# A change to a kernel

A Trainium2 kernel in raw Bass. Each change is traced through the code before it is run; then its result is given, and at the end why.

## The inputs

From the reference program:

~~~python
kernel_name = 'mk_macaron_d1_jaxref_r8_90a7e0'
_drawn_inputs = setup_inputs
def setup_inputs(seed: int=0):
    np.random.seed(seed)
    _w = jnp.asarray
    def _L0_attn_setup():
        import jax, jax.numpy as jnp
        import numpy as np
        N_HEAD = 16
        EPS = 1e-05
        ROPE_BASE = 10000.0
        key = jax.random.key(seed)
        ks = jax.random.split(key, 6)
        B, T, C = (2, 256, 128)
        s = 0.02
        return {'x': jax.random.normal(ks[0], (B, T, C), dtype=jnp.float32), 'wq': jax.random.normal(ks[1], (C, C), dtype=jnp.float32) * s, 'wk': jax.random.normal(ks[2], (C, C), dtype=jnp.float32) * s, 'wv': jax.random.normal(ks[3], (C, C), dtype=jnp.float32) * s, 'wproj': jax.random.normal(ks[4], (C, C), dtype=jnp.float32) * s, 'g_rms': jnp.ones((C // N_HEAD,), dtype=jnp.float32)}
    _L0_attn_in = _L0_attn_setup()
    def _L0_ffn_setup():
        import jax, jax.numpy as jnp
        import numpy as np
        D_MODEL, D_FF, N_EXP = (128, 512, 8)
        key = jax.random.key(seed)
        ks = jax.random.split(key, 8)
        s = lambda fan_in: 1.0 / np.sqrt(fan_in)
        x = jax.random.normal(ks[0], (4, 256, D_MODEL), dtype=jnp.float32)
        Wr = jax.random.uniform(ks[1], (N_EXP, D_MODEL), jnp.float32, -s(D_MODEL), s(D_MODEL))
        br = jax.random.uniform(ks[2], (N_EXP,), jnp.float32, -s(D_MODEL), s(D_MODEL))
        W1 = jax.random.uniform(ks[3], (N_EXP, D_FF, D_MODEL), jnp.float32, -s(D_MODEL), s(D_MODEL))
        b1 = jax.random.uniform(ks[4], (N_EXP, D_FF), jnp.float32, -s(D_MODEL), s(D_MODEL))
        W2 = jax.random.uniform(ks[5], (N_EXP, D_MODEL, D_FF), jnp.float32, -s(D_FF), s(D_FF))
        b2 = jax.random.uniform(ks[6], (N_EXP, D_MODEL), jnp.float32, -s(D_FF), s(D_FF))
        return {'x': x, 'Wr': Wr, 'br': br, 'W1': W1, 'b1': b1, 'W2': W2, 'b2': b2}
    _L0_ffn_in = _L0_ffn_setup()
    _d = {'L0_attn_x': _L0_attn_in['x'], 'L0_attn_wq': _L0_attn_in['wq'], 'L0_attn_wk': _L0_attn_in['wk'], 'L0_attn_wv': _L0_attn_in['wv'], 'L0_attn_wproj': _L0_attn_in['wproj'], 'L0_attn_g_rms': _L0_attn_in['g_rms'], 'L0_ffn_Wr': _L0_ffn_in['Wr'], 'L0_ffn_br': _L0_ffn_in['br'], 'L0_ffn_W1': _L0_ffn_in['W1'], 'L0_ffn_b1': _L0_ffn_in['b1'], 'L0_ffn_W2': _L0_ffn_in['W2'], 'L0_ffn_b2': _L0_ffn_in['b2']}
    _x0 = _d['L0_attn_x']
    _d['L0_attn_x'] = jax.random.normal(jax.random.fold_in(jax.random.key(seed), 1), (16, 256, 128), dtype=_x0.dtype)
    del _x0
    return _d
def setup_inputs(seed=0):
    import zlib
    import numpy as np
    out = dict(_drawn_inputs(seed))
    spreads = {'L0_attn_g_rms': (1.0, 0.6)}
    factors = {'L0_attn_wq': 6.196, 'L0_attn_wk': 8.0, 'L0_attn_wv': 5.443, 'L0_attn_wproj': 5.307}
    for name, (base, spread) in spreads.items():
        noise = np.random.default_rng([zlib.crc32(name.encode()), seed]).standard_normal(out[name].shape)
        drawn = base * np.exp(spread * noise) if base else spread * noise
        out[name] = jnp.asarray(drawn.astype(out[name].dtype))
    for name, factor in factors.items():
        out[name] = (out[name] * factor).astype(out[name].dtype)
    return out
~~~

## The kernel

This version passes the check below. Parts that the changes do not touch are left out, as marked.

~~~python
import concourse.bass as bass
from concourse import mybir
from contextlib import ExitStack
import numpy as np
P = 128
SEQ_TILES = 2
N_SEQ = 16
N_TILES = N_SEQ * SEQ_TILES
T = SEQ_TILES * P
N_HEAD = 16
HD = P // N_HEAD
N_EXP = 8
D_FF = 512
FC = D_FF // P
EPS = 1e-5
S_TILES = N_TILES + N_EXP - 1
CH = 4
N_CHUNK = N_TILES // CH
GH = 4
N_GRP = N_HEAD // GH
R_XS = 8
R_WS = 3
R_YS = 3
LEAD = 5
SPLIT = 3 * HD
R_QK = 8
R_V = 5
MAX_LEAD = 6
QKT_LEAD = 7
FIRST = -18
def program(nc, x, wqkvT, wpT, g_rms, wrT, br, w1T, b1, w2T, b2,
            ident, before, ones, expert_rank, tile_start, rope_cos, rope_sin, out):
    F32, F32R, I32, BF16 = mybir.dt.float32, mybir.dt.float32r, mybir.dt.int32, mybir.dt.bfloat16
    ALU, ACT, AX = mybir.AluOpType, mybir.ActivationFunctionType, mybir.AxisListType.X
    ds = bass.ds
    rows = nc.dram_tensor("rows", [N_TILES * P, 2 * P], F32).ap()
    mid = nc.dram_tensor("mid", [N_TILES * P, P], F32).ap()
    x_tiles = x.rearrange("(j p) d -> p j d", p=P)
    row_tiles = rows.rearrange("(j p) d -> p j d", p=P)
    mid_tiles = mid.rearrange("(j p) d -> p j d", p=P)
    ctx = ExitStack()
    with ctx:
        def sb(name, shape, dt=F32):
            return ctx.enter_context(nc.sbuf_tensor(name, shape, dt))
        def pb(name, shape=(P, 512), dt=F32):
            return ctx.enter_context(nc.psum_tensor(name, list(shape), dt))
        def sem(name):
            return ctx.enter_context(nc.semaphore(name))
        XX = sb("XX", [P, N_TILES, 2 * P])
        X, XN = XX[:, :, 0:P], XX[:, :, P:2 * P]
        W2 = sb("W2", [P, N_EXP * D_FF])
        B2 = sb("B2", [P, N_EXP * P])
        B1rows = sb("B1rows", [N_EXP * FC, P])
        B1T = sb("B1T", [P, N_EXP * FC])
        Wqkv = sb("Wqkv", [P, 3 * P])
        Wp = sb("Wp", [P, P])
        Wr = sb("Wr", [P, N_EXP])
        Br = sb("Br", [P, N_EXP])
        I = sb("I", [P, P])
        Before = sb("Before", [P, P])
        Ones = sb("Ones", [P, P])
        Rank = sb("Rank", [P, N_EXP])
        Start = sb("Start", [1, S_TILES])
        G8 = sb("G8", [P, HD])
        Cos = sb("Cos", [P, SEQ_TILES, HD])
        Sin = sb("Sin", [P, SEQ_TILES, HD])
        RopeA = sb("RopeA", [P, SEQ_TILES, 2, HD])
        RopeB = sb("RopeB", [P, SEQ_TILES, 2, HD])
        St = sb("St", [P, N_TILES, 6])
        Mean = sb("Mean", [P, N_TILES])
        Dm = sb("Dm", [P, N_TILES])
        Var = sb("Var", [P, N_TILES])
        LnVar = sb("LnVar", [P, N_TILES])
        NegMr = sb("NegMr", [P, N_TILES])
        Rstd = sb("Rstd", [P, N_TILES])
        XnT = sb("XnT", [P, 2, CH * P])
        Lg = sb("Lg", [P, N_TILES, N_EXP])
        Shift = sb("Shift", [P, N_TILES, N_EXP])
        WrSum = sb("WrSum", [P, N_EXP])
        Hot = sb("Hot", [P, N_TILES, N_EXP])
        Seen = sb("Seen", [P, N_TILES, N_EXP])
        Mx = sb("Mx", [P, N_TILES])
        OneCol = sb("OneCol", [P, N_TILES])
        Base = sb("Base", [P, N_EXP])
        Pad = sb("Pad", [P, N_EXP])
        PadI = sb("PadI", [P, N_EXP], I32)
        End = sb("End", [P, N_EXP])
        SlotF = sb("SlotF", [P, N_TILES])
        SlotI = sb("SlotI", [P, N_TILES], I32)
        ExpC = sb("ExpC", [1, S_TILES, N_EXP])
        ExpF = sb("ExpF", [1, S_TILES])
        ExpI = sb("ExpI", [1, S_TILES], I32)
        Mod = sb("Mod", [P, N_TILES], I32)
        Div = sb("Div", [P, N_TILES], I32)
        ModF = sb("ModF", [P, N_TILES])
        DivF = sb("DivF", [P, N_TILES])
        Col = sb("Col", [P, P], BF16)
        TileCol = sb("TileCol", [P, S_TILES], BF16)
        FromEnd = sb("FromEnd", [P, N_TILES], BF16)
        Row = sb("Row", [P, 1])
        AtCol = sb("AtCol", [P, N_TILES, P], BF16)
        AtTile = sb("AtTile", [P, N_TILES, S_TILES], BF16)
        Ids = sb("Ids", [P, N_TILES, 2, S_TILES], BF16)
        TokLo = sb("TokLo", [P, S_TILES])
        TokF = sb("TokF", [P, S_TILES])
        TokI = sb("TokI", [P, S_TILES], I32)
        Xs = sb("Xs", [P, R_XS, 2 * P])
        XsT = sb("XsT", [P, 2, P])
        Ws = sb("Ws", [P, R_WS, D_FF])
        Bs = sb("Bs", [P, 2, FC])
        HsT = sb("HsT", [P, 2, FC, P])
        Ys = sb("Ys", [P, R_YS, P])
        QkRaw = sb("QkRaw", [P, 2, 2, SEQ_TILES, P])
        Vg = sb("Vg", [P, R_V, SEQ_TILES, N_GRP, GH * 32 + HD + 1])
        Sq = sb("Sq", [P, 2, 2, SEQ_TILES, P])
        Ss = sb("Ss", [P, 2, SEQ_TILES * 2 * N_HEAD])
        Rr = sb("Rr", [P, 2, SEQ_TILES * 2 * N_HEAD])
        Rot = sb("Rot", [P, 2, 2, SEQ_TILES, P])
        RotB = sb("RotB", [P, 2, SEQ_TILES, P])
        Rn = sb("Rn", [P, 2, SEQ_TILES * 2 * N_HEAD, HD])
        Zero = sb("Zero", [P, HD])
        HL = sb("HL", [P, 2, 2, SEQ_TILES, N_HEAD, 4, HD], F32R)
# ... lines 123 to 125 left out
        Pt = sb("Pt", [P, 2, GH, SEQ_TILES, T])
        YuT = sb("YuT", [P, N_GRP, T])
        Rden = sb("Rden", [P, SEQ_TILES * N_HEAD // 2, 2])
        Yn = sb("Yn", [P, SEQ_TILES, P])
        YnT = sb("YnT", [P, T])
        PS = pb("PS", [P, 8, 512])
# ... lines 132 to 177 left out
        filled7 = sem("filled7")
        emptied7 = sem("emptied7")
        ss_sum = sem("ss_sum")
        ss_ready = sem("ss_ready")
# ... lines 182 to 196 left out
        N_ALL = N_SEQ * N_GRP
        END = N_ALL + 9
        LN = ((N_CHUNK, slice(0, N_TILES)),
# ... lines 200 to 203 left out
        ROUTE_AT = list(range(N_ALL - 6, N_ALL + 1)) + [N_ALL + 5]
        def group(m):
            return 0 <= m < N_ALL
        def seq(n, lead):
            b, r = divmod(n + lead, N_GRP)
            return b if r == 0 and 0 <= b < N_SEQ else -1
        def score_bank(m, pair):
            return 4 if pair else 0 if m % 2 and group(m + MAX_LEAD) else 2
        def max_bank(m, pair):
            return 2 * ((m + pair) % 2)
        use6, use7 = {}, {}
        for n in range(FIRST, END):
            for what, lead in (("yb", -5), ("nmaxT", 2), ("proj", -8)):
                if seq(n, lead) >= 0:
                    use7[what, seq(n, lead)] = len(use7) + 1
            if seq(n, -7) >= 0 or seq(n, 17) >= 0:
                use7["turn", n] = len(use7) + 1
            if group(n - 1) and n % 2 == 0:
                use6["yu", n // 2 - 1] = len(use6) + 1
            for what, lead in (("qkv0", 16), ("qkv1", 14)):
                if seq(n, lead) >= 0:
                    use6[what, seq(n, lead)] = len(use6) + 1
            if group(n + QKT_LEAD):
                use7["qkT", n + QKT_LEAD] = len(use7) + 1
        def count(n, u):
            return len(range(u, n + 1, R_YS))
        @block.sync
        def _(sp):
# ... lines 232 to 240 left out
            for dst, src in ((W2, w2T), (B2, b2.partition_broadcast(P)), (Wqkv, wqkvT),
                             (G8, g_rms.partition_broadcast(P)), (Cos, rope_cos), (Sin, rope_sin)):
                sp.dma_start(dst[:], src).then_inc(w_in, 16)
            for g in range(N_GRP):
                for h in range(GH):
                    at = 2 * GH * HD * (g // 2) + 2 * HD * h + HD * (g % 2)
# ... lines 247 to 265 left out
            for b in range(N_SEQ):
                sp.wait_ge(emptied7, use7["nmaxT", b])
                for g in range(N_GRP):
                    sp.dma_start(QkT[SPLIT:P:32, (N_GRP * b + g) % R_QK, 0, :].bitcast(F32),
                                 NmaxT[g:P:32, b % 2, :].bitcast(F32)).then_inc(max_in[(N_GRP * b + g) % R_QK], 16)
            experts(1)
            for u in range(R_YS):
                sp.wait_ge(y_out[u], 16 * count(2 * S_TILES - 1, u))
        @block.gpsimd
        def _(pool):
# ... lines 276 to 292 left out
                def gather(t):
                    n = K0 + t
                    u = n % R_XS
                    if n >= R_XS:
                        pool.wait_ge(xsT_ps, n - R_XS + 1)
                        pool.wait_ge(y_ready, n - R_XS + 1)
                    pool.indirect_dma_start(
                        Xs[:, u, :], None, rows,
                        bass.IndirectOffsetOnAxis(ap=TokI[:, t:t + 1], axis=0),
                        bounds_check=N_TILES * P - 1, oob_is_err=False).then_inc(xs_in[u], 16)
                def scatter(t):
                    n = K0 + t
                    u = n % R_YS
                    pool.wait_ge(y_ready, n + 1)
                    pool.indirect_dma_start(
                        dst, bass.IndirectOffsetOnAxis(ap=TokI[:, t:t + 1], axis=0),
                        Ys[:, u, :], None,
                        bounds_check=N_TILES * P - 1, oob_is_err=False).then_inc(y_out[u], 16)
# ... lines 311 to 339 left out
            def split(b):
                u = b % 2
                pool.wait_ge(rn_ready, b + 1)
                if b >= 2:
                    pool.wait_ge(filled7, use7["qkT", N_GRP * (b - 2) + N_GRP - 1])
                n = SEQ_TILES * N_HEAD
                for qk, slots in ((0, slice(0, 3, 2)), (1, slice(0, 2))):
# ... lines 347 to 356 left out
                last.then_inc(hl_ready, 1)
            for n in range(FIRST, END):
                if seq(n, 12) == 0:
                    split(0)
# ... lines 361 to 368 left out
        def _(pe):
            def turn_chunk(c, bank):
                for u in range(CH):
                    last = nc.tensor.transpose(PS[:, bank, u * P:(u + 1) * P], X[:, CH * c + u, :], I[:])
                last.then_inc(xnT_ps, 1)
            def logits(k, c, bank):
                pe.wait_ge(xnT_ready, N_CHUNK * k + c + 1)
                for u in range(CH):
                    j = CH * c + u
                    last = nc.tensor.matmul(PS[:, bank, j * N_EXP:(j + 1) * N_EXP],
                                            XnT[:, c % 2, u * P:(u + 1) * P], Wr[:],
                                            start=True, stop=True)
                last.then_inc(logits_ps, 1)
            def totals(k):
                pe.wait_ge(totals_ready, k + 1)
                tot = Seen[:, N_TILES - 1, :]
                nc.tensor.matmul(PS[:, 3, 0:N_EXP], Before[:], tot, start=True, stop=True)
                nc.tensor.matmul(PS[:, 3, N_EXP:2 * N_EXP], Ones[:], tot, start=True, stop=True).then_inc(counts_ps, 1)
            def invert(k):
                pe.wait_ge(ids_ready, 2 * k + 2)
                for j in range(N_TILES):
                    if j % (N_TILES // 2) == 0:
                        pe.wait_ge(at_col, 2 * k + 2 * j // N_TILES + 1)
                    last = nc.tensor.matmul(PS[:, 3, 0:2 * S_TILES], AtCol[:, j, :],
                                            Ids[:, j, :, :].rearrange("p a t -> p (a t)"),
                                            start=(j == 0), stop=(j == N_TILES - 1))
                last.then_inc(tok_ps, 1)
            def experts(k):
                K0 = k * S_TILES
                def x_transpose(t):
                    n = K0 + t
                    pe.wait_ge(xs_in[n % R_XS], 16 * (n // R_XS + 1))
                    if n >= 2:
                        pe.wait_ge(xsT_ready, n - 1)
                    nc.tensor.transpose(PS[:, n % 2, 0:P], Xs[:, n % R_XS, P:2 * P], I[:]).then_inc(xsT_ps, 1)
                def up(t):
                    n = K0 + t
                    pe.wait_ge(xsT_ready, n + 1)
                    pe.wait_ge(ws_in[n % R_WS], 16 * (n // R_WS + 1))
                    if n >= 2:
                        pe.wait_ge(hA_ready, n - 1)
                        pe.wait_ge(hB_ready, n - 1)
                    for c in range(FC):
                        last = nc.tensor.matmul(PS[:, 2 + 2 * (n % 2) + c // 2, (c % 2) * P:(c % 2 + 1) * P],
                                                Ws[:, n % R_WS, c * P:(c + 1) * P], XsT[:, n % 2, :],
                                                start=True, stop=True)
                    last.then_inc(h_ps, 1)
                def down(t):
                    n = K0 + t
                    e = pe.value_load(ExpI[0:1, t:t + 1], min_val=0, max_val=N_EXP - 1)
                    pe.wait_ge(hA_ready, n + 1)
                    pe.wait_ge(hB_ready, n + 1)
                    if n >= 2:
                        pe.wait_ge(y_ready, n - 1)
                    for c in range(FC):
                        last = nc.tensor.matmul(PS[:, 6 + n % 2, 0:P], HsT[:, n % 2, c, :],
                                                W2[:, ds(e * D_FF + c * P, P)], start=(c == 0), stop=(c == FC - 1))
                    last.then_inc(y_ps, 1)
                pe.wait_ge(slots_ready, k + 1)
                x_transpose(0)
                for t in range(S_TILES + 1):
                    if t < S_TILES:
                        up(t)
                    if t + 1 < S_TILES:
                        x_transpose(t + 1)
                    if t >= 1:
                        down(t - 1)
            pe.wait_ge(turn_in, 16 * 2)
            for c in range(N_CHUNK + 1):
                if c < N_CHUNK:
                    pe.wait_ge(x_in[c], 16)
                    if c >= 2:
                        pe.wait_ge(xnT_ready, c - 1)
                    turn_chunk(c, c % 2)
                if c >= 1:
                    logits(0, c - 1, 2)
                if c == N_CHUNK // 2:
                    pe.wait_ge(route_in, 16 * 5)
                    nc.tensor.matmul(PS[:, 5, 0:N_EXP], Ones[:], Wr[:], start=True, stop=True).then_inc(wr_sum, 1)
            pe.wait_ge(b1_in, 16)
            nc.tensor.transpose(PS[:, 4, 0:N_EXP * FC], B1rows[:], I[0:N_EXP * FC, 0:N_EXP * FC]).then_inc(b1_ps, 1)
            totals(0)
            invert(0)
            pe.wait_ge(w_in, 16 * 6)
            experts(0)
            def project_qkv(b, tt):
                if tt == 0:
                    pe.wait_ge(emptied7, use7["turn", N_GRP * b - 17])
                if use6[f"qkv{tt}", b] > 1:
                    pe.wait_ge(emptied6, use6[f"qkv{tt}", b] - 1)
                nc.tensor.matmul(PS[:, 6, 0:3 * P], XnT[:, b % 2, tt * P:(tt + 1) * P], Wqkv[:],
                                 start=True, stop=True).then_inc(filled6, 1)
            def qk_transpose(m):
                b, g = divmod(m, N_GRP)
                u = b % 2
                heads = slice(GH * g, GH * (g + 1))
                if g == 0:
                    pe.wait_ge(hl_ready, b + 1)
                before7 = [k for k, v in use7.items() if v == use7["qkT", m] - 1]
                if before7 and before7[0][0] != "qkT":
                    pe.wait_ge(emptied7, use7["qkT", m] - 1)
                for qk in range(2):
                    for tt in range(SEQ_TILES):
                        v = HL[:, u, qk, tt, heads].bitcast(F32).rearrange("p h s d -> p (h s d)")
                        last = nc.tensor.transpose(PS[:, 7, qk * T + tt * P:qk * T + (tt + 1) * P], v, I[:])
                last.then_inc(filled7, 1)
            def max_scores(m, pair):
                if pair == 0:
                    pe.wait_ge(emptied7, use7["qkT", m])
                if pair == 0 and m:
                    pe.wait_ge(smax_ready, 2 * m)
                if pair == 1 and group(m - MAX_LEAD):
                    pe.wait_ge(exp_ready, 2 * (m - MAX_LEAD) + 1)
                elif pair == 1 and m:
                    pe.wait_ge(smax_ready, 2 * m - 1)
                for tt in range(SEQ_TILES):
                    for h in (2 * pair, 2 * pair + 1):
                        rows = slice(32 * h, 32 * h + SPLIT)
                        last = nc.tensor.matmul(PS[:, max_bank(m, pair) + h % 2, tt * T:(tt + 1) * T],
                                                QkT[rows, m % R_QK, 0, tt * P:(tt + 1) * P],
                                                QkT[rows, m % R_QK, 1, :], start=True, stop=True)
                last.then_inc(smax_ps, 1)
            def max_transpose(b):
                pe.wait_ge(smax_ready, 2 * N_GRP * (b + 1))
                if not group(N_GRP * b - 2 + MAX_LEAD):
                    pe.wait_ge(emptied7, use7["nmaxT", b] - 1)
                for tt in range(SEQ_TILES):
                    last = nc.tensor.transpose(PS[:, 7, tt * P:(tt + 1) * P], Smax[:, b % 2, tt, :], I[:])
                last.then_inc(filled7, 1)
            def scores(m):
                b, g = divmod(m, N_GRP)
                pe.wait_ge(max_in[m % R_QK], 16 * (m // R_QK + 1))
                pe.wait_ge(smax_ready, min(2 * (m + MAX_LEAD - 1) + 1, 2 * N_ALL))
                if m:
                    pe.wait_ge(exp_ready, 2 * m)
                for c in range(SEQ_TILES):
                    for h in range(GH):
                        rows = slice(32 * h, 32 * h + SPLIT + 1)
                        last = nc.tensor.matmul(PS[:, score_bank(m, h // 2) + h % 2, c * T:(c + 1) * T],
                                                QkT[rows, m % R_QK, 1, c * P:(c + 1) * P],
                                                QkT[rows, m % R_QK, 0, :], start=True, stop=True)
                last.then_inc(score_ps, 1)
            def values(m):
                b, g = divmod(m, N_GRP)
                if m == N_ALL - 1:
                        pe.wait_ge(exp_ready, 2 * m + 2)
                if m % 2 == 0 and use6["yu", m // 2] > 1:
                    pe.wait_ge(emptied6, use6["yu", m // 2] - 1)
                weights = Vg[:, b % R_V].rearrange("p t k c -> p t (k c)")
                for c in range(SEQ_TILES):
                    for h in range(GH):
                        at = (GH * 32 + HD + 1) * g + 32 * h - (HD + 1) * (g % 2)
                        last = nc.tensor.matmul(PS[32 * h:32 * h + 32, 6, 0:T], weights[:, c, at:at + 32], Pt[:, m % 2, h, c, :],
                                                start=(m % 2 == 0 and c == 0), stop=(m % 2 == 1 and c == SEQ_TILES - 1))
                if m % 2 == 1:
                    last.then_inc(filled6, 1)
            def y_transpose(b):
                pe.wait_ge(emptied6, use6["yu", 2 * b + 1])
                for tt in range(SEQ_TILES):
                    for p in range(2):
                        at = (2 * tt + p) * P
                        last = nc.tensor.transpose(PS[:, 7, at:at + P], YuT[:, (2 * b + p) % N_GRP, tt * P:(tt + 1) * P], I[:])
                last.then_inc(filled7, 1)
            def turn(n):
                b, c = seq(n, -7), seq(n, 17)
                if b >= 0:
                    pe.wait_ge(emptied7, use7["yb", b])
                    for tt in range(SEQ_TILES):
                        last = nc.tensor.transpose(PS[:, 7, tt * P:(tt + 1) * P], Yn[:, tt, :], I[:])
                if c >= 0:
                    pe.wait_ge(xn_seq, c + 1)
                    for tt in range(SEQ_TILES):
                        last = nc.tensor.transpose(PS[:, 7, T + tt * P:T + (tt + 1) * P], XN[:, SEQ_TILES * c + tt, :], I[:])
                last.then_inc(filled7, 1)
            def project(b):
                pe.wait_ge(emptied7, use7["turn", N_GRP * b + 7])
                for tt in range(SEQ_TILES):
                    last = nc.tensor.matmul(PS[:, 7, tt * P:(tt + 1) * P], YnT[:, tt * P:(tt + 1) * P], Wp[:],
                                            start=True, stop=True)
                last.then_inc(filled7, 1)
            pe.wait_ge(wp_in, 16 * N_HEAD)
            for n in range(FIRST, END):
                if group(n):
                    scores(n)
                if group(n + MAX_LEAD):
                    max_scores(n + MAX_LEAD, 0)
                elif n % N_GRP != 3 and ("yb", seq(n, -5)) in use7:
                    pe.wait_ge(emptied7, use7["yb", seq(n, -5)] - 1)
                if seq(n, -5) >= 0:
                    y_transpose(seq(n, -5))
                if seq(n, 2) >= 0:
                    max_transpose(seq(n, 2))
                if seq(n, -8) >= 0:
                    project(seq(n, -8))
                if ("turn", n) in use7:
                    turn(n)
                if group(n - 1):
                    values(n - 1)
                if group(n + QKT_LEAD) and not group(n - 1):
                    qk_transpose(n + QKT_LEAD)
                if group(n + MAX_LEAD):
                    max_scores(n + MAX_LEAD, 1)
                if group(n + QKT_LEAD) and group(n - 1):
                    qk_transpose(n + QKT_LEAD)
                if seq(n, 16) >= 0:
                    project_qkv(seq(n, 16), 0)
                if seq(n, 14) >= 0:
                    project_qkv(seq(n, 14), 1)
                if n - 1 in ROUTE_AT:
                    logits(1, ROUTE_AT.index(n - 1), 1)
                if n in ROUTE_AT:
                    c = ROUTE_AT.index(n)
                    if c == 0:
                        pe.wait_ge(smax_ready, 2 * N_ALL)
                    else:
                        pe.wait_ge(xnT_ready, N_CHUNK + c)
                    pe.wait_ge(emptied7, use7["proj", 2 * c + 1])
                    turn_chunk(c, 0)
            totals(1)
            invert(1)
            experts(1)
        @block.scalar
        def _(act):
            def copy(dst, src):
                return nc.scalar.activation(dst, src, ACT.Copy)
            def inverse_deviation(i):
                _, r = LN[i]
                act.wait_ge(ln_var, i + 1)
                nc.scalar.activation(LnVar[:, r], Var[:, r], ACT.Ln).then_inc(ln_log, 1)
                act.wait_ge(ln_log, i + 1)
                nc.scalar.activation(Rstd[:, r], LnVar[:, r], ACT.Exp, scale=-0.5).then_inc(ln_rstd, 1)
            def chunk_copy(k, c, bank):
                act.wait_ge(xnT_ps, k * N_CHUNK + c + 1)
                if c >= 2:
                    act.wait_ge(logits_ps, k * N_CHUNK + c - 1)
                copy(XnT[:, c % 2, :], PS[:, bank, :]).then_inc(xnT_ready, 1)
            def normalise_rows(k, c):
                if c == 0:
                    act.wait_ge(ln_shift, k + 1)
                for j in range(CH * c, CH * (c + 1)):
                    last = nc.scalar.activation(XN[:, j, :], X[:, j, :], ACT.Identity,
                                                bias=NegMr[:, j:j + 1], scale=Rstd[:, j:j + 1])
                last.then_inc(xn_ready, 1)
            def ids(k):
                act.wait_ge(at_tile, k + 1)
                act.wait_ge(const_done, 11)
                if k:
                    act.wait_ge(tok_ps, k)
                nc.scalar.activation(Ids[:, :, 1, :], AtTile[:], ACT.Copy, scale=Row[:, 0:1]).then_inc(ids_ready, 1)
            def experts(k):
                K0 = k * S_TILES
                def x_evacuate(t):
                    n = K0 + t
                    act.wait_ge(xsT_ps, n + 1)
                    if n >= 2:
                        act.wait_ge(h_ps, n - 1)
                    copy(XsT[:, n % 2, :], PS[:, n % 2, 0:P]).then_inc(xsT_ready, 1)
                def relu(t):
                    n = K0 + t
                    act.wait_ge(h_ps, n + 1)
                    act.wait_ge(bs_ready, n + 1)
                    if n >= 2:
                        act.wait_ge(y_ps, n - 1)
                    for c in range(2):
                        last = nc.scalar.activation(HsT[:, n % 2, c, :], PS[:, 2 + 2 * (n % 2), c * P:(c + 1) * P],
                                                    ACT.Relu, bias=Bs[:, n % 2, c:c + 1])
                    last.then_inc(hA_ready, 1)
                x_evacuate(0)
                for t in range(S_TILES):
                    relu(t)
                    if t + 1 < S_TILES:
                        x_evacuate(t + 1)
            nc.scalar.preload_act_table_set("natural_log_exp_and_others")
            for c in range(N_CHUNK):
                if c == N_CHUNK // 2:
                    inverse_deviation(0)
                chunk_copy(0, c, c % 2)
                if c > N_CHUNK // 2:
                    normalise_rows(0, c - N_CHUNK // 2 - 1)
            act.wait_ge(b1_ps, 1)
            copy(B1T[:], PS[:, 4, 0:N_EXP * FC]).then_inc(b1_ready, 1)
            for c in range(N_CHUNK // 2 - 1, N_CHUNK):
                normalise_rows(0, c)
            ids(0)
            experts(0)
            inverse_deviation(1)
            def exps(m, pair):
                if pair == 0:
                    act.wait_ge(score_ps, m + 1)
                nc.scalar.activation(Pt[:, m % 2, 2 * pair:2 * pair + 2, :, :].rearrange("p h c t -> p (h c t)"),
                                     PS[:, score_bank(m, pair):score_bank(m, pair) + 2, :].rearrange("p h t -> p (h t)"),
                                     ACT.Exp, bias=1.0).then_inc(exp_ready, 1)
            def yu_copy(j):
                b = j // 2
                act.wait_ge(filled6, use6["yu", j])
                if b >= 2:
                    act.wait_ge(filled7, use7["yb", b - 2])
                copy(YuT[:, j % N_GRP, :], PS[:, 6, 0:T]).then_inc(emptied6, 1)
            def max_copy(b):
                act.wait_ge(filled7, use7["nmaxT", b])
                if b >= 2:
                    act.wait_ge(score_ps, N_GRP * (b - 1))
                nc.scalar.activation(NmaxT[:, b % 2, :], PS[:, 7, 0:T], ACT.Copy, bias=-1.0, scale=-1.0).then_inc(emptied7, 1)
            def turn_copy(n):
                b, c = seq(n, -7), seq(n, 17)
                act.wait_ge(filled7, use7["turn", n])
                if b >= 0:
                    last = copy(YnT[:], PS[:, 7, 0:T])
                if c >= 0:
                    if c >= 2:
                        act.wait_ge(filled6, use6["qkv1", c - 2])
                    last = copy(XnT[:, c % 2, 0:T], PS[:, 7, T:2 * T])
                last.then_inc(emptied7, 1)
            def qkv_copy(b, tt):
                act.wait_ge(filled6, use6[f"qkv{tt}", b])
# ... lines 684 to 692 left out
                copy(Vg[:, b % R_V, tt, :, 0:GH * 32].rearrange("p k (h r) -> p k h r", r=32)[:, :, :, 0:HD],
                     PS[:, 6, 2 * P:3 * P].rearrange("p (k h d) -> p k h d", k=N_GRP, d=HD)).then_inc(emptied6, 1)
            def qkT_copy(m):
                act.wait_ge(filled7, use7["qkT", m])
                if m >= R_QK:
                    act.wait_ge(score_ps, m - R_QK + 1)
                copy(QkT[:, m % R_QK].rearrange("p q t -> p (q t)"), PS[:, 7, :]).then_inc(emptied7, 1)
            def inverse_root(b):
                u = b % 2
                act.wait_ge(ss_ready, b + 1)
                if b >= 2:
                    act.wait_ge(rn_ready, b - 1)
                nc.scalar.activation(Rr[:, u], Ss[:, u], ACT.Ln).then_inc(ln_ready, 1)
                act.wait_ge(ln_ready, b + 1)
                nc.scalar.activation(Rr[:, u], Rr[:, u], ACT.Exp, scale=-0.5).then_inc(rr_ready, 1)
            for n in range(FIRST, END):
                if n == -13:
                    inverse_deviation(2)
                if n == 11:
                    inverse_deviation(3)
                if group(n):
                    exps(n, 0)
                if seq(n, 2) >= 0:
                    max_copy(seq(n, 2))
                if ("turn", n) in use7:
                    turn_copy(n)
                if group(n):
                    exps(n, 1)
                if group(n - 1) and n % 2 == 0:
                    yu_copy(n // 2 - 1)
                if group(n + QKT_LEAD):
                    qkT_copy(n + QKT_LEAD)
                if seq(n, 12) >= 0:
                    inverse_root(seq(n, 12))
# ... lines 727 to 738 left out
        def _(dve):
            def link(ins):
                links[0] += 1
                ins.then_inc(step_done, 1)
                dve.wait_ge(step_done, links[0])
            links = [0]
            tt_, ts_ = nc.vector.tensor_tensor, nc.vector.tensor_scalar
            def stats(first, count):
                for j in range(first, first + count):
                    last = nc.vector.bn_stats(St[:, j, :], X[:, j, :])
                last.then_inc(stats_done, 1)
            def layernorm(i):
                done, r = LN[i]
                dve.wait_ge(stats_done, done)
                tt_(Mean[:, r], St[:, r, 1], St[:, r, 4], ALU.add)
                tt_(Dm[:, r], St[:, r, 1], St[:, r, 4], ALU.subtract)
                link(tt_(Var[:, r], St[:, r, 2], St[:, r, 5], ALU.add))
                ts_(Mean[:, r], Mean[:, r], 0.5, None, ALU.mult)
                link(tt_(Dm[:, r], Dm[:, r], Dm[:, r], ALU.mult))
                link(nc.vector.scalar_tensor_tensor(out=Var[:, r], in0=Dm[:, r], scalar=P / 4.0, in1=Var[:, r],
                                                    op0=ALU.mult, op1=ALU.add))
                ts_(Var[:, r], Var[:, r], 1.0 / P, EPS, ALU.mult, ALU.add).then_inc(ln_var, 1)
            def logit_shift(k):
                shape = [P, N_TILES, N_EXP]
                dve.wait_ge(ln_rstd, 4 * k + 1)
                nc.vector.scalar_tensor_tensor(out=NegMr[:], in0=Mean[:], scalar=-1.0, in1=Rstd[:],
                                               op0=ALU.mult, op1=ALU.mult).then_inc(ln_shift, 1)
                dve.wait_ge(ln_shift, k + 1)
                if k == 0:
                    dve.wait_ge(route_in, 16 * 5)
                    dve.wait_ge(wr_sum, 1)
                    link(nc.vector.tensor_copy(WrSum[:], PS[:, 5, 0:N_EXP]))
                link(tt_(Shift[:], NegMr[:].unsqueeze(2).to_broadcast(shape), WrSum[:].unsqueeze(1).to_broadcast(shape), ALU.mult))
                link(tt_(Shift[:], Shift[:], Br[:].unsqueeze(1).to_broadcast(shape), ALU.add))
# ... lines 773 to 838 left out
                def load(t):
                    n = K0 + t
                    e = dve.value_load(ExpI[0:1, t:t + 1], min_val=0, max_val=N_EXP - 1)
                    if n >= 2:
                        dve.wait_ge(hA_ready, n - 1)
                        dve.wait_ge(hB_ready, n - 1)
                    nc.vector.tensor_copy(Bs[:, n % 2, :], B1T[:, ds(e * FC, FC)]).then_inc(bs_ready, 1)
                    dve.wait_ge(xs_in[n % R_XS], 16 * (n // R_XS + 1))
                    xs = Xs[:, n % R_XS, 0:P]
                    tt_(xs, xs, B2[:, ds(e * P, P)], ALU.add).then_inc(xb_ready, 1)
                def relu(t):
                    n = K0 + t
                    dve.wait_ge(h_ps, n + 1)
                    dve.wait_ge(bs_ready, n + 1)
                    if n >= 2:
                        dve.wait_ge(y_ps, n - 1)
                    for c in range(2, FC):
                        last = ts_(HsT[:, n % 2, c, :], PS[:, 3 + 2 * (n % 2), (c - 2) * P:(c - 1) * P],
                                   Bs[:, n % 2, c:c + 1], 0.0, ALU.add, ALU.max)
                    last.then_inc(hB_ready, 1)
                def output(t):
                    n = K0 + t
                    dve.wait_ge(y_ps, n + 1)
                    dve.wait_ge(xb_ready, n + 1)
                    if n >= R_YS:
                        dve.wait_ge(y_out[n % R_YS], 16 * count(n - 1, n % R_YS))
                    nc.vector.scalar_tensor_tensor(out=Ys[:, n % R_YS, :], in0=PS[:, 6 + n % 2, 0:P], scalar=0.5,
                                                   in1=Xs[:, n % R_XS, 0:P],
                                                   op0=ALU.mult, op1=ALU.add).then_inc(y_ready, 1)
                load(0)
                for t in range(S_TILES + 1):
                    if t < S_TILES:
                        relu(t)
                    if t + 1 < S_TILES:
                        load(t + 1)
                    if t >= 1:
                        output(t - 1)
            def reload(a, b):
                for c in range(a, b):
                    dve.wait_ge(mid_in[c], 16)
                    stats(CH * c, CH)
            link(nc.vector.memset(OneCol[:], 1.0))
            for c in range(N_CHUNK):
                dve.wait_ge(x_in[c], 16)
                stats(CH * c, CH)
            layernorm(0)
            logit_shift(0)
            route(0)
            experts(0)
            half = HD // 2
            for qk in range(2):
                scale = HD ** -0.5 if qk == 0 else 1.0
                for a, c in ((0, half), (half, 0)):
                    wide = [P, SEQ_TILES, half]
                    g_same = G8[:, a:a + half].unsqueeze(1).to_broadcast(wide)
                    g_swap = G8[:, c:c + half].unsqueeze(1).to_broadcast(wide)
                    nc.vector.scalar_tensor_tensor(out=RopeA[:, :, qk, a:a + half], in0=Cos[:, :, a:a + half],
                                                   scalar=scale, in1=g_same, op0=ALU.mult, op1=ALU.mult)
                    last = nc.vector.scalar_tensor_tensor(out=RopeB[:, :, qk, a:a + half], in0=Sin[:, :, a:a + half],
                                                          scalar=scale, in1=g_swap, op0=ALU.mult, op1=ALU.mult)
            last.then_inc(tables_ready, 1)
            dve.wait_ge(tables_ready, 1)
            reload(0, 1)
            layernorm(1)
            def xn(b):
                dve.wait_ge(ln_rstd, 2 if b < 2 else 3 if b < 8 else 4)
                for j in range(SEQ_TILES * b, SEQ_TILES * (b + 1)):
                    last = ts_(XN[:, j, :], X[:, j, :], Mean[:, j:j + 1], Rstd[:, j:j + 1],
                               ALU.subtract, ALU.mult)
                last.then_inc(xn_seq, 1)
            def sums(b):
                u = b % 2
                dve.wait_ge(emptied6, use6["qkv1", b])
                if b >= 2:
                    dve.wait_ge(rr_ready, b - 1)
                nc.vector.tensor_reduce(Ss[:, u], Sq[:, u].rearrange("p q t (h d) -> p (q t h) d", d=HD),
                                        AX, ALU.add).then_inc(ss_sum, 1)
                dve.wait_ge(ss_sum, b + 1)
                ts_(Ss[:, u], Ss[:, u], 1.0 / HD, EPS, ALU.mult, ALU.add).then_inc(ss_ready, 1)
            def normalise(b):
                u = b % 2
                dve.wait_ge(rr_ready, b + 1)
                dve.wait_ge(rot_ready, SEQ_TILES * (b + 1))
                if b >= 2:
                    dve.wait_ge(hl_ready, b - 1)
                n = SEQ_TILES * 2 * N_HEAD
                tt_(Rn[:, u], Rot[:, u].rearrange("p q t (h d) -> p (q t h) d", d=HD),
                    Rr[:, u].unsqueeze(2).to_broadcast([P, n, HD]), ALU.mult).then_inc(rn_ready, 1)
            def maxima(m, pair):
                b, g = divmod(m, N_GRP)
                dve.wait_ge(smax_ps, 2 * m + pair + 1)
                if b >= 2:
                    dve.wait_ge(filled7, use7["nmaxT", b - 2])
                at = 64 * pair + g
                nc.vector.tensor_reduce(Smax[:, b % 2, :, at:at + 33:32].rearrange("p t h -> p h t"),
                                        PS[:, max_bank(m, pair):max_bank(m, pair) + 2, :].rearrange("p h (t s) -> p h t s", s=T),
                                        AX, ALU.max).then_inc(smax_ready, 1)
            def y_normalise(b):
                dve.wait_ge(filled7, use7["yb", b])
                yb = PS[:, 7, :].rearrange("p (n r) -> p n r", r=32)[:, :, 0:2 * (HD + 1)].rearrange("p n (j r) -> p n j r", j=2)
                nc.vector.reciprocal(Rden[:], yb[:, :, :, HD]).then_inc(rden_ready, 1)
                dve.wait_ge(rden_ready, b + 1)
                if b >= 1:
                    dve.wait_ge(filled7, use7["turn", N_GRP * (b - 1) + 7])
                tt_(Yn[:].rearrange("p t (n j d) -> p (t n) j d", j=2, d=HD), yb[:, :, :, 0:HD],
                    Rden[:].unsqueeze(3).to_broadcast([P, SEQ_TILES * N_HEAD // 2, 2, HD]), ALU.mult)\
                    .then_inc(emptied7, 1)
            def residual(b):
                dve.wait_ge(filled7, use7["proj", b])
                xs = X[:, SEQ_TILES * b:SEQ_TILES * (b + 1), :]
                tt_(xs, PS[:, 7, 0:T].rearrange("p (t d) -> p t d", d=P), xs, ALU.add).then_inc(emptied7, 1)
                dve.wait_ge(emptied7, use7["proj", b])
                stats(SEQ_TILES * b, SEQ_TILES)
            for n in range(FIRST, END):
                if group(n + MAX_LEAD):
                    maxima(n + MAX_LEAD, 0)
                if seq(n, -5) >= 0:
                    y_normalise(seq(n, -5))
                if seq(n, -8) >= 0:
                    residual(seq(n, -8))
                if group(n + MAX_LEAD):
                    maxima(n + MAX_LEAD, 1)
                if seq(n, 18) >= 0:
                    xn(seq(n, 18))
                if n == -13:
                    reload(1, 4)
                    layernorm(2)
                if seq(n, 13) >= 0:
                    sums(seq(n, 13))
                if seq(n, 11) >= 0:
                    normalise(seq(n, 11))
                if n in (1, 3, 5, 7):
                    reload(4 + n // 2, 5 + n // 2)
                if n == 9:
                    layernorm(3)
            layernorm(4)
            logit_shift(1)
            route(1)
            experts(1)
def kernel(**inputs):
    import concourse.bacc as bacc
    from concourse.bass_utils import run_bass_kernel_spmd
    def lay(a):
        return np.ascontiguousarray(a)
    a = {n.replace("L0_attn_", "").replace("L0_ffn_", ""): np.asarray(v) for n, v in inputs.items()}
    inv_freq = (1.0 / np.float32(10000.0) ** (np.arange(0, HD, 2, dtype=np.float32) / np.float32(HD))).astype(np.float32)
    freqs = np.outer(np.arange(T, dtype=np.float32), inv_freq).astype(np.float32)
    def bf16(v):
        import ml_dtypes
        return v.astype(ml_dtypes.bfloat16).astype(np.float32).reshape(SEQ_TILES, P, HD // 2).transpose(1, 0, 2)
    cos, sin = bf16(np.cos(freqs)), bf16(np.sin(freqs))
    row = np.arange(P)
    arrays = {
        "x": lay(a["x"].reshape(N_TILES * P, P)),
        "wqkvT": lay(np.concatenate([a["wq"].T, a["wk"].T, a["wv"].T], 1)),
        "wpT": lay(a["wproj"].T),
        "g_rms": lay(a["g_rms"]),
        "wrT": lay(a["Wr"].T),
        "br": lay(a["br"]),
        "w1T": lay(a["W1"].transpose(2, 0, 1).reshape(P, N_EXP * D_FF)),
        "b1": lay(a["b1"].reshape(N_EXP * D_FF)),
        "w2T": lay(a["W2"].reshape(N_EXP, P, FC, P).transpose(3, 0, 2, 1).reshape(P, N_EXP * D_FF)),
        "b2": lay(a["b2"].reshape(N_EXP * P)),
        "ident": np.eye(P, dtype=np.float32),
        "before": (row[:, None] < row[None, :]).astype(np.float32),
        "ones": np.ones((P, P), np.float32),
        "expert_rank": np.tile(N_EXP - np.arange(N_EXP, dtype=np.float32), (P, 1)),
        "tile_start": (P * np.arange(S_TILES, dtype=np.float32))[None, :],
        "rope_cos": lay(np.concatenate([cos, cos], -1)),
        "rope_sin": lay(np.concatenate([sin, -sin], -1)),
    }
    nc = bacc.Bacc("TRN2", target_bir_lowering=False, num_devices=1)
    args = [nc.dram_tensor(n, v.shape, mybir.dt.from_np(v.dtype), kind="ExternalInput").ap() for n, v in arrays.items()]
    out = nc.dram_tensor("out", (N_TILES * P, P), mybir.dt.float32, kind="ExternalOutput").ap()
    program(nc, *args, out)
    r = run_bass_kernel_spmd(nc, [arrays], core_ids=[0])
    return r.results[0]["out"].reshape(N_SEQ, T, P)
~~~

## The check

Each version is built for the chip and then run in the instruction-level simulator with its race detector on. The run must end, and the outputs must be finite and agree with the reference within bounds. A version can fail by a data race, a semaphore race, a deadlock, NaN or inf, wrong values, a read of memory that it has not written, or a refusal by the build. The simulator fills memory that was never written with NaN and refuses most reads of bytes that still belong to an earlier tile. The race detector takes semaphore waits and drains, with what follows from them, as order. Queue order serves between TensorE's matmuls and transposes, except in the row-tile case below; on another engine it does not order a compute instruction's write after an earlier compute instruction's read, whatever the distance. It also counts as data races, when nothing orders them, two engines on one PSUM bank and 32-partition quadrant, reads included; two matmuls from different row tiles of one tiling mode into one bank and quadrant; and two Pool instructions in which different Q7 cores both read or both write the same 16 partitions, the cores being counted from each operand's start partition. A wait on an engine's compute instruction covers its earlier compute instructions. Most reads of SBUF or PSUM bytes last written under another tensor's name are refused, padding included.

## Change 1, to the kernel above

~~~diff
--- before.py
+++ after.py
@@ -26,8 +26,8 @@
 R_QK = 8
 R_V = 5
 MAX_LEAD = 6
-QKT_LEAD = 7
-FIRST = -18
+QKT_LEAD = 8
+FIRST = -20
 def program(nc, x, wqkvT, wpT, g_rms, wrT, br, w1T, b1, w2T, b2,
             ident, before, ones, expert_rank, tile_start, rope_cos, rope_sin, out):
     F32, F32R, I32, BF16 = mybir.dt.float32, mybir.dt.float32r, mybir.dt.int32, mybir.dt.bfloat16
@@ -464,8 +464,7 @@
                 heads = slice(GH * g, GH * (g + 1))
                 if g == 0:
                     pe.wait_ge(hl_ready, b + 1)
-                before7 = [k for k, v in use7.items() if v == use7["qkT", m] - 1]
-                if before7 and before7[0][0] != "qkT":
+                if use7["qkT", m] > 1:
                     pe.wait_ge(emptied7, use7["qkT", m] - 1)
                 for qk in range(2):
                     for tt in range(SEQ_TILES):
@@ -490,8 +489,7 @@
                 last.then_inc(smax_ps, 1)
             def max_transpose(b):
                 pe.wait_ge(smax_ready, 2 * N_GRP * (b + 1))
-                if not group(N_GRP * b - 2 + MAX_LEAD):
-                    pe.wait_ge(emptied7, use7["nmaxT", b] - 1)
+                pe.wait_ge(emptied7, use7["nmaxT", b] - 1)
                 for tt in range(SEQ_TILES):
                     last = nc.tensor.transpose(PS[:, 7, tt * P:(tt + 1) * P], Smax[:, b % 2, tt, :], I[:])
                 last.then_inc(filled7, 1)
@@ -524,6 +522,7 @@
                     last.then_inc(filled6, 1)
             def y_transpose(b):
                 pe.wait_ge(emptied6, use6["yu", 2 * b + 1])
+                pe.wait_ge(emptied7, use7["yb", b] - 1)
                 for tt in range(SEQ_TILES):
                     for p in range(2):
                         at = (2 * tt + p) * P
@@ -531,8 +530,9 @@
                 last.then_inc(filled7, 1)
             def turn(n):
                 b, c = seq(n, -7), seq(n, 17)
+                if use7["turn", n] > 1:
+                    pe.wait_ge(emptied7, use7["turn", n] - 1)
                 if b >= 0:
-                    pe.wait_ge(emptied7, use7["yb", b])
                     for tt in range(SEQ_TILES):
                         last = nc.tensor.transpose(PS[:, 7, tt * P:(tt + 1) * P], Yn[:, tt, :], I[:])
                 if c >= 0:
@@ -541,7 +541,7 @@
                         last = nc.tensor.transpose(PS[:, 7, T + tt * P:T + (tt + 1) * P], XN[:, SEQ_TILES * c + tt, :], I[:])
                 last.then_inc(filled7, 1)
             def project(b):
-                pe.wait_ge(emptied7, use7["turn", N_GRP * b + 7])
+                pe.wait_ge(emptied7, use7["proj", b] - 1)
                 for tt in range(SEQ_TILES):
                     last = nc.tensor.matmul(PS[:, 7, tt * P:(tt + 1) * P], YnT[:, tt * P:(tt + 1) * P], Wp[:],
                                             start=True, stop=True)
@@ -552,8 +552,6 @@
                     scores(n)
                 if group(n + MAX_LEAD):
                     max_scores(n + MAX_LEAD, 0)
-                elif n % N_GRP != 3 and ("yb", seq(n, -5)) in use7:
-                    pe.wait_ge(emptied7, use7["yb", seq(n, -5)] - 1)
                 if seq(n, -5) >= 0:
                     y_transpose(seq(n, -5))
                 if seq(n, 2) >= 0:
@@ -562,12 +560,12 @@
                     project(seq(n, -8))
                 if ("turn", n) in use7:
                     turn(n)
-                if group(n - 1):
-                    values(n - 1)
                 if group(n + QKT_LEAD) and not group(n - 1):
                     qk_transpose(n + QKT_LEAD)
                 if group(n + MAX_LEAD):
                     max_scores(n + MAX_LEAD, 1)
+                if group(n - 1):
+                    values(n - 1)
                 if group(n + QKT_LEAD) and group(n - 1):
                     qk_transpose(n + QKT_LEAD)
                 if seq(n, 16) >= 0:
@@ -958,15 +956,17 @@
                     residual(seq(n, -8))
                 if group(n + MAX_LEAD):
                     maxima(n + MAX_LEAD, 1)
-                if seq(n, 18) >= 0:
-                    xn(seq(n, 18))
+                if seq(n, 20) >= 0:
+                    xn(seq(n, 20))
                 if n == -13:
                     reload(1, 4)
                     layernorm(2)
                 if seq(n, 13) >= 0:
                     sums(seq(n, 13))
-                if seq(n, 11) >= 0:
+                if seq(n, 11) >= 0 and n != -7:
                     normalise(seq(n, 11))
+                if n == -6:
+                    normalise(1)
                 if n in (1, 3, 5, 7):
                     reload(4 + n // 2, 5 + n // 2)
                 if n == 9:
~~~

### Trace

1. The diff, in order.
 - `QKT_LEAD` 7→8 and `FIRST` -18→-20: the numbering of `use7` and the trips of every engine loop.
 - `qk_transpose`: waits for `emptied7` at use-1 whatever the previous use is.
 - `max_transpose`: unconditional wait at use-1.
 - `y_transpose`: new wait at use-1.
 - `turn`: new wait at use-1; `yb` wait removed.
 - `project`: use-1 replaces the `turn` wait.
 - PE loop: the `elif` wait is removed.
 - PE loop: `values(n - 1)` (bank 6, `Pt`, `Vg`) moves after `max_scores(.., 1)`.
 - DVE: `xn` lead 18→20; `normalise(1)` moves from n=-7 to n=-6.

2. Bank 7 numbering. The `use7` order within a trip is yb, nmaxT, proj, turn, qkT. Residues of n mod 4 are yb 1, nmaxT 2, proj 0, turn 3, so at most one of them comes before the qkT of a trip. First uses: turn -17 is 1, turn -13 is 2, turn -9 is 3, qkT(0) at n=-8 is 4, qkT(1) at -7 is 5. PE emits y_transpose, max_transpose, project, turn, then one of the two `qk_transpose` sites. The emission order equals the numbering.

3. Can `emptied7` be met by different increments? ACT increments it for nmaxT, turn and qkT; DVE for yb and proj. Every fill now waits for use-1: qkT by `if use7["qkT", m] > 1`, turn likewise, the other three always. So fill k is issued only after emptying k-1, and emptying k waits for `filled7` at k. The increments form a chain, which closes the semaphore question.

4. Removed waits. `turn(n)` reads `Yn` from yb(b) at n-2; the wait at turn-1 is at or beyond yb, and the chain covers it. `project(b)` at n=4b+8 reads `YnT` copied at turn 4b+7; proj-1 is qkT(4b+15) or, in the tail, that turn. Both cover the copy. The removed `elif` guarded y_transpose in the tail: at n=57, yb(13) now waits for proj(12) itself.

5. The QkT ring with lead 8: `qkT_copy(n+8)` writes slot n%8, still read by `scores(n)`. Its line is `act.wait_ge(score_ps, m - R_QK + 1)`, value n+1, which is scores(n) finished. PE issues scores(n) at the head of trip n, before the transpose, so no cycle arises. Trip 0: m=8, slot 0, score_ps ≥ 1. Trip 55: m=63, slot 7, score_ps ≥ 56. `max_scores` on that slot came earlier on PE and is covered.

6. The maxima DMA writes row SPLIT of slots 4b..4b+3 after `emptied7` of nmaxT(b), at n=4b-2. The copy of qkT(4b+3) happens at n=4b-5, earlier in the chain, so the DMA lands after the copy. The next copy into the slot waits for scores, which waited for `max_in`. For NmaxT reuse, `max_copy(b)` waits score_ps 4(b-1), whose scores consumed all DMAs of b-2. Closed.

7. HL readiness: qkT(4b) at n=4b-8 needs `hl_ready` b+1, thus rn_ready b+1. normalise(b) runs at 4b-11, which is -11 for b=0 and -3 for b=2, with qkT(8) at n=0. For b=1 it runs at -6 and qkT(4) comes at -4. At -6 DVE first runs maxima(0,0) and maxima(0,1), which need max_scores(0) at PE trip -6, which needs the copy of qkT(0) from -8. That needs only split(0), with rn_ready 1. No cycle. Order on rn_ready stays 0, 1, 2. The DVE condition `n != -7` and the call at -6 give exactly one call.

8. Could the pool's order stall this? At n=4b-8, qk_transpose(4b) precedes project_qkv(b+2, 0) on PE; before the change, the transpose came one trip later, after it. A split(b) queued behind rope work for b+2 would form a cycle. The calls after `split(0)` and the body of qkv_copy are left out, so this stays open. The printed inputs of split(b), from normalise(b) at 4b-11 and qkv1(b) at 4b-14, are all early.

9. HL reuse: split(b) waits for `filled7` of qkT(4(b-2)+3), now emitted at 4b-13, so it is satisfied sooner. inverse_root(2) at n=-4 needs rn_ready 1; inverse_root(3) at 0 needs rn_ready 2, given at DVE -6. Fine.

10. The `xn` move: xn(0) at -20, xn(1) at -16, xn(2) at -12, xn(8) at 12, xn(15) at 40. xn(2) needs ln_rstd 3: layernorm(2) at DVE -13 and inverse_deviation(2) at ACT -13, both earlier. xn(8) needs 4: layernorm(3) at 9, inverse_deviation(3) at ACT 11. ACT reaches 11 after exps(10); scores(10) needs maxima(15,0) at DVE trip 9. No cycle. turn reads XN(c) under `pe.wait_ge(xn_seq, c + 1)`. residual(b) writes X long after.

11. `values` move. values(n-1) reads Pt[(n-1)%2]; scores(n) at the trip's head waited for exp_ready 2n, both pairs of n-1. For m=63 the explicit wait to 128 stands. exps(n+1) overwrites that Pt half after score_ps n+2, issued at trip n+1 after values(n-1). A wait on a PE instruction covers the earlier ones.

12. Bank 6 order: in an even trip, yu is numbered before qkv0/qkv1, and values still precedes project_qkv. The two halves of an accumulation are values(even m) at trip m+1 and values(m+1) at trip m+2; only other banks are written between. The Trainium skill says `first_mm` clears only its own bank and written quadrants, so the bits in bank 6 survive max_scores. Vg slot b%5: the last reader of b-5 is values(4b-17) in trip 4b-16, still before project_qkv(b,0).

13. Row tiles: max_scores(n+6,1) shares bank 2 or 0 with scores(n), from other row tiles. `pe.wait_ge(exp_ready, 2 * (m - MAX_LEAD) + 1)` orders them. The value matmuls span all 128 rows and use bank 6 alone. Bank 7 transposes are full-height.

14. Deadlock in a middle trip, n=21: scores(21), max 0, y_transpose(4) waits for qkT(28) copied in ACT trip 20, whose score_ps 21 is met. qk_transpose(29) waits for yb(4) on DVE, whose maxima(27,0) input has been issued. Max 1 waits for exps(21,0). Trip 58: nmaxT(15) waits for yb(13), emptied in DVE trip 57; smax_ready 128 follows there.

15. Route chunks in bank 0 keep their waits: n=58 waits smax_ready 128 and proj(1). The last, n=69, waits proj(15) from n=68. Unchanged and satisfiable. Trips -20 and -19 add no work other than xn(0).

16. Weighed: every printed hazard closes. The riskiest new access is the copy of qkT(n+8) into the slot scores(n) reads, closed by the score_ps wait. What remains is the unprinted Pool order of step 8. The forecast is a pass.

Verdict before the run: it passes the check (chance of passing: 85 in 100).

### Result

The version passed the check. It also gave the right result on a Trainium2 chip.

## Why change 1 passed

A near version failed with a data race:

~~~text
PsumBankConflict: PSUM bank conflict (core 0): Activation READ(PS) and the earlier PE WRITE(PS) both use PSUM bank 7, partitions 0-31, and nothing orders them: the earlier instruction is PE instruction #470 and engine Activation is only synchronized with PE instructions through #465.
Prior Instruction I-4612 :  PE Matmult out=[dt.float32@PS_set+3968:[[4096, 128], [1, 128]]] in=[dt.float32@I_set:[[128, 128], [1, 128]], dt.float32@HL_set+1664:[[4096, 128], [1, 128]]] start_tensor_calc=True stop_tensor_calc=True is_transpose=True tile_size=(128, 128) tile_position=(0, 0)  update:S[filled7]++1
[cut]
~~~

From that version to this one:

~~~diff
--- before.py
+++ after.py
@@ -465,6 +465,5 @@
                 if g == 0:
                     pe.wait_ge(hl_ready, b + 1)
-                before7 = [k for k, v in use7.items() if v == use7["qkT", m] - 1]
-                if before7 and before7[0][0] != "qkT":
+                if use7["qkT", m] > 1:
                     pe.wait_ge(emptied7, use7["qkT", m] - 1)
                 for qk in range(2):
~~~

Raising `QKT_LEAD` to 8 most easily breaks bank 7. `qk_transpose(m)` fills `PS[:, 7, ...]`, and ACT's `qkT_copy` empties it. With lead 7, trip n first ran `max_scores(n + MAX_LEAD, 0)`, which waits for `use7["qkT", n + 6]`. That was exactly the transpose before qkT(n+7), so the old code could skip its own wait after another qkT. With lead 8 the previous fill is qkT(n+7), while max_scores still waits only for qkT(n+6), and in trip -7, where qkT(1) is filled, no max_scores is issued at all. The line that keeps it right is `pe.wait_ge(emptied7, use7["qkT", m] - 1)` under `if use7["qkT", m] > 1`.

The near version kept `before7[0][0] != "qkT"`. Its message names an ACT read and a PE write in bank 7, ACT being synchronized only through PE #465 and the write being #470. The offsets decode to qk 1, tt 1, g 1 with even b: PS 3968 = 7·512 + 384, HL 1664 = 1024 + 512 + 128. The pair is likely qkT(1)'s last transpose and the copy of qkT(0). The rule, from the message and the Trainium skill's PSUM page, is that two engines may not use one bank and quadrant unordered.

The trace in hindsight. The forecast was right. Step 3 decided it: every fill, "qkT by `if use7["qkT", m] > 1`" included, follows the previous emptying. It was argued for the semaphore, but the same chain orders the bank 7 accesses that collided in the near version. Step 16 ranked the QkT slot copy as riskiest; the near run shows the break in bank 7. Step 4 picks a wrong example for the removed `elif`: at n=57 `group(n + MAX_LEAD)` still holds (m=63), so that branch never ran there. It guarded only yb(14) at n=61 and yb(15) at n=65. The step's conclusion stands, since every y_transpose now waits for its own use-1. Step 8's doubt about the unprinted Pool order, which rests on left-out lines of split's callers and qkv_copy, is settled for this build by the finished run.

To carry over. When a software-pipeline lead grows, recount which earlier use each borrowed wait covers. A skipped wait on a shared PSUM bank may have relied on another call's wait that now reaches one use too few.
